# A change to a kernel

A Trainium2 kernel in raw Bass. Each change is traced through the code before it is run; then its result is given, and at the end why.

## The inputs

The reference program's inputs, by name, type and shape:

~~~text
x: float32 [2, 256, 128]
ctx_1024: float32 [2, 512, 128]
mask_BxS2_ff1: float32 [2, 512]
mask_SxS2_bk0: bool [256, 512]
mask_BxS2_ik1: int32 [2, 512]
L0_xattn_w_q: float32 [16, 128, 64]
L0_xattn_w_k: float32 [16, 128, 64]
L0_xattn_w_v: float32 [16, 128, 64]
L0_xattn_w_o: float32 [1024, 128]
L0_xattn_b_o: float32 [128]
L0_ffn_tile_sigs: float32 [8, 128]
L0_ffn_W: float32 [8, 128, 128]
L0_ffn_b: float32 [8, 128]
L1_xattn_Wq: float32 [128, 128]
L1_xattn_Wk: float32 [128, 128]
L1_xattn_Wv: float32 [128, 128]
L1_xattn_Wo: float32 [128, 128]
L1_ffn_Wq: float32 [128, 128]
L1_ffn_bq: float32 [128]
L1_ffn_Wk: float32 [128, 128]
L1_ffn_bk: float32 [128]
L1_ffn_Wv: float32 [128, 128]
L1_ffn_bv: float32 [128]
L1_ffn_Wo: float32 [128, 128]
L1_ffn_bo: float32 [128]
L1_ffn_ln1_g: float32 [128]
L1_ffn_ln1_b: float32 [128]
L1_ffn_ln2_g: float32 [128]
L1_ffn_ln2_b: float32 [128]
L1_ffn_gate_w: float32 [128, 8]
L1_ffn_gate_b: float32 [8]
L1_ffn_W1: float32 [8, 128, 512]
L1_ffn_b1: float32 [8, 512]
L1_ffn_W2: float32 [8, 512, 128]
L1_ffn_b2: float32 [8, 128]
L2_xattn_ln_gamma: float32 [128]
L2_xattn_ln_beta: float32 [128]
L2_xattn_w_q: float32 [128, 1024]
L2_xattn_w_kv: float32 [128, 2048]
L2_xattn_w_out: float32 [1024, 128]
L2_xattn_b_out: float32 [128]
L2_xattn_gate: float32 [1]
L2_ffn_weight: float32 [128, 128]
L2_ffn_bias: float32 [128]
L2_ffn_delta_w: float32 [128, 4]
L2_ffn_delta_act: float32 [1]
L3_xattn_Wq: float32 [128, 128]
L3_xattn_bq: float32 [128]
L3_xattn_Wk: float32 [128, 128]
L3_xattn_bk: float32 [128]
L3_xattn_Wv: float32 [128, 128]
L3_xattn_bv: float32 [128]
L3_ffn_attention_mask: float32 [4, 1, 512, 512]
L3_ffn_position_ids: int32 [4, 512]
L3_ffn_router_w: float32 [128, 1]
L3_ffn_router_b: float32 [1]
L3_ffn_wq: float32 [128, 128]
L3_ffn_wk: float32 [128, 128]
L3_ffn_wv: float32 [128, 128]
L3_ffn_wo: float32 [128, 128]
L3_ffn_w1: float32 [128, 512]
L3_ffn_w2: float32 [512, 128]
L3_ffn_ln1: float32 [128]
L3_ffn_ln2: float32 [128]
~~~

## The kernel

This version passes the check below. Parts that the changes do not touch are left out, as marked.

~~~python
from contextlib import ExitStack
import concourse.bass as bass
from concourse import mybir
F32 = mybir.dt.float32
F16 = mybir.dt.float16
BF16 = mybir.dt.bfloat16
I32 = mybir.dt.int32
U8 = mybir.dt.uint8
ALU = mybir.AluOpType
ACT = mybir.ActivationFunctionType
AX = mybir.AxisListType
P = 128
B, S, D = 2, 256, 128
SK = 512
NT = B * S // P
NC = B * SK // P
TOK = B * S
CTX = B * SK
H = 16
DH = 64
DN = 8
INNER = H * DH
# ... lines 23 to 31 left out
PARTS = ((0, 0), (1, 0), (0, 1))
SLOTS = 32
NSEL = int(0.125 * S) - 1
GS = B * SLOTS
# ... lines 36 to 38 left out
PPI = 2
# ... lines 40 to 45 left out
    def __init__(self, name, heads, keys, dv, mask=None, scale=1.0):
        self.name, self.heads, self.keys, self.dv = name, heads, keys, dv
        self.mask, self.scale = mask, scale
# ... lines 49 to 53 left out
L0X = Attention("L0x", H, SK, DH, mask="zero", scale=1.0 / DH)
L2X = Attention("L2x", H, SK, DH, scale=DH ** -0.5)
class Packed:
    def __init__(self, name, keys, mask=False, scale=1.0):
        self.name, self.keys, self.mask, self.scale = name, keys, mask, scale
# ... lines 59 to 86 left out
def build(nc, A, out):
    with ExitStack() as ctx:
        def sb(name, shape, dt=F32):
            return ctx.enter_context(nc.sbuf_tensor(name, shape, dt))
        named = {}
        def sem(name):
            if name not in named:
                named[name] = ctx.enter_context(nc.semaphore(name.replace(".", "_")))
            return named[name]
        bank = {b: ctx.enter_context(nc.psum_tensor(f"ps{b}", [P, 512], F32))[:] for b in ["S0", "S1", "O", "M"]}
        pairs = [ctx.enter_context(nc.psum_tensor(f"pspair{k}", [P, 2, 512], F32)) for k in range(2)]
        for k, b in enumerate(["S2", "S3", "T0", "T1"]):
            bank[b] = pairs[k // 2][:, k % 2, :]
        full = {b: sem(f"full_{b}") for b in bank}
        free = {b: sem(f"free_{b}") for b in bank}
        fills = {b: 0 for b in bank}
        at = {}
        def take(pe, name, b, times=1):
            at[name] = (b, fills[b])
            if fills[b]:
                pe.wait_ge(free[b], fills[b])
            fills[b] += times
            return bank[b]
        def filled(eng, name, n=0):
            b, k = at[name]
            eng.wait_ge(full[b], k + 1 + n)
            return bank[b]
        def emptied(eng, name, n=0):
            b, k = at[name]
            eng.wait_ge(free[b], k + 1 + n)
# ... lines 117 to 124 left out
        one = sb("one", [P, 1])
        minus_half = sb("minus_half", [P, NT])
        heads_of = sb("heads_of", [P, H])
        ident16 = sb("ident16", [P, P], F16)
        identb = sb("identb", [P, P], BF16)
        key_one = sb("key_one", [P, HG + 1])
        before = sb("before", [P, E, E])
        ctxT = sb("ctxT", [P, CTX])
        ctxTm = sb("ctxTm", [P, CTX])
        bigw = sb("bigw", [P, 4, INNER])
        Amat = sb("Amat", [P, H, D])
# ... lines 136 to 141 stand in the diff
        cmpE = O[:, 0, 0:NT * S // 2].bitcast(F16).rearrange("p (t j) -> p t j", t=NT)
        cmpA = O[:, 1, 0:NT * S // 2].bitcast(F16).rearrange("p (t j) -> p t j", t=NT)
        qm = O[:, 2, :].rearrange("p (h k) -> p h k", h=H)
        s3 = O[:, 3, 0:H * GS // 2].rearrange("p (k j) -> p k j", j=GS)
        p3 = Amat[:, 0:4, :].rearrange("p a c -> p (a c)").rearrange("p (k j) -> p k j", j=GS)
        p3T = Amat[:, 8:12, :]
        Ast = [sb(f"Ast{k}", [P, D]) for k in range(2)]
        Qst = [sb(f"Qst{k}", [P, 2 * TOK], F16) for k in range(2)]
        PP = sb("PP", [P, 8, SK])
        Pb = [PP[:, k, :] for k in range(4)]
        PT = [PP[:, 4 + k, :] for k in range(4)]
        PTH = [PT[k][:].bitcast(F16)[:, 0:SK] for k in range(4)]
        PTL = [PT[k][:].bitcast(F16)[:, SK:2 * SK] for k in range(4)]
        VH = V[:, 0:4, :].rearrange("p a c -> p (a c)").bitcast(F16).rearrange("p (k c) -> p k c", k=NC)
        VL = V[:, 4:8, :].rearrange("p a c -> p (a c)").bitcast(F16).rearrange("p (k c) -> p k c", k=NC)
        scores_m = sb("scores_m", [P, 4, SK])
        Sm = [scores_m[:, k, :] for k in range(4)]
        Zt = sb("Zt", [P, SK])
        HT16 = [O[:, 2 * k:2 * k + 2, :].rearrange("p a c -> p (a c)").bitcast(F16)
# ... lines 161 to 166 stand in the diff
        Z = sb("Z", [P, UPI])
        rZ = sb("rZ", [P, 2, UPH])
        ln_st = sb("ln_st", [P, NT, 6])
        ln_mv = sb("ln_mv", [P, NT, 2])
        ln_ve = sb("ln_ve", [P, NT])
        ln_rs = sb("ln_rs", [P, NT])
        XN = [sb(f"XN{k}", [P, NT, D]) for k in range(2)]
        XT = [sb(f"XT{k}", [P, TOK]) for k in range(2)]
        X16 = XT[1][:].bitcast(F16).rearrange("p (h t) -> p h t", h=2)
# ... lines 176 to 188 left out
        mask_in = sb("mask_in", [P, 2, SK], U8)
        mask_b = sb("mask_b", [P, 2, SK])
        mask_n = sb("mask_n", [P, 2, SK], BF16)
        mask_i = sb("mask_i", [P, CTX], I32)
# ... lines 193 to 207 left out
        earlier = sb("earlier", [P, 2, S])
# ... lines 209 to 213 left out
        amask = sb("amask", [P, NT, S])
# ... lines 215 to 225 left out
        count_w = sb("count_w", [P, 4], F16)
# ... lines 227 to 246 left out
        kT1 = sb("kT1", [P, CTX])
        qT1 = sb("qT1", [P, TOK])
        maskf = mask_b[:].rearrange("p q s -> p (q s)")
        KW = maskf.bitcast(F16)
        zero_m = [Zt[:].bitcast(BF16)[:, k * SK:(k + 1) * SK] for k in range(2)]
        P32 = [t[:].rearrange("p t d -> p (t d)") for t in (acc, y_sb)]
        Kst = [KW, Amat[:, 0:8, :].rearrange("p a c -> p (a c)").bitcast(F16)]
        K32 = tmp[:].rearrange("p t d -> p (t d)")
        minus16 = G[:, 0, 0, :].bitcast(F16)
        OT = [bigw[:, c // 2, c % 2 * TOK:(c % 2 + 1) * TOK] for c in range(6)] + [kT1[:, 0:TOK], kT1[:, TOK:2 * TOK]]
# ... lines 257 to 262 stand in the diff
        Kaug = scores_m[:].rearrange("p a c -> p (a c)").bitcast(F16).rearrange("p (g c) -> p g c", g=NG)
        Qm = [Ast[k][:].bitcast(F16) for k in range(2)]
        ON = O[:, 0, 0:NT * D].rearrange("p (t d) -> p t d", t=NT)
        Kaug1 = O[:, 2, :].bitcast(F16).rearrange("p (g c) -> p g c", g=NG)
        KX_of = {"L1x": Kaug, "L1f": Kaug1}
        Vaug = O[:, 1:3, :].rearrange("p a c -> p (a c)")[:, 0:NC * H * VR].rearrange("p (k h d) -> p k h d", k=NC, h=H)
        RSEL = O[:, 3, :].bitcast(F16).rearrange("p (s h x) -> p s h x", s=4, h=H)
        m16 = Amat[:, 8:10, :].rearrange("p a c -> p (a c)").bitcast(F16).rearrange("p (k q c) -> p k q c", k=2, q=2)
        maskT = Amat[:, 10:14, :].rearrange("p a c -> p (a c)").bitcast(BF16).rearrange("p (k q) -> p k q", k=SK // P)
# ... lines 272 to 286 left out
        colp = {n: cols[:, E * NF + k:E * NF + k + 1] for k, n in enumerate(COLS)}
        shortp, k0 = {}, 0
        for name, n in SHORT:
            shortp[name] = short[:, k0:k0 + n]
            k0 += n
        def wide(t):
# ... lines 293 to 298 stand in the diff
            if fills[b]:
                pe.wait_ge(free[b], fills[b])
            for _ in range(n):
                pe.matmul(bank[b], ident16[:], ident16[:].unsqueeze(1).broadcast_to([P, 4, P]), start=True, stop=True)
        def pe_ln(pe, name, src):
            ps = take(pe, f"{name}.xt", "M")
            for t in range(NT):
                pe.wait_ge(sem(f"{name}.xn"), t + 1)
                mm = pe.transpose(ps[:, t * P:(t + 1) * P], src[:, t, :], ident[:])
            mm.then_inc(full["M"], 1)
        def pe_first_keys(pe, a, src, load):
            pe.wait_ge(sem(load), 2 * 16)
            for b in range(B):
                pe_one(pe, f"{a.name}.K{b}", f"T{b}", bigw[:, 1, 0:P], src[:, b * SK:(b + 1) * SK])
        def pe_first_query(pe, a, xT):
            emptied(pe, f"{a.name}.xt")
            pe_one(pe, f"{a.name}.Q", "M", bigw[:, 0, 0:P], xT[:])
        def pe_wide_values(pe, L, parts, banks="S0 S1 S2 S3"):
            names = banks.split()
            if L == "L0":
                pe.wait_ge(sem("ld.L0v"), 16)
            else:
                pe.wait_ge(sem("ld.L2"), 2 * 16)
            for n in parts:
                b = names[n % len(names)]
                ps = take(pe, f"{L}.V{n}", b)
# ... lines 325 to 330 stand in the diff
            c, half = n // 2, n % 2
            pe_one(pe, f"L2.V{n}", b, ctxT[:, c * P:(c + 1) * P], bigw[:, 2, half * 512:(half + 1) * 512])
        def pe_attention(pe, a, KT, xT, last_v, W=None, load=None):
            n = a.name
            y = []
            at[f"{n}.proj"] = ("M", fills["M"])
            fills["M"] += a.per * (NPAIR - 1)
# ... lines 338 to 344 left out
            fills["O"] += a.units // UPH
            def reuse(name, k):
                b, base = at[name]
                if not isinstance(k, int) or base + k > 0:
                    pe.wait_ge(free[b], base + k)
# ... lines 350 to 358 stand in the diff
            def pair_scores(i, j):
                k, b, q = j // UPP, (j // UPH) % B, (j // 2) % 2
                if j % UPH == 0:
                    if isinstance(i, int) and i == 0 and k == 0:
                        for name in ("K0", "Q") if b == 0 else ("K1",):
                            emptied(pe, f"{n}.{name}")
                    elif b == 0:
                        emptied(pe, f"{n}.proj", a.per * (PPI * i + k) - 2)
                    else:
                        pe.wait_ge(sem(f"{n}.ksplit"), PPI * i + k)
                for hh in range(2):
                    reuse(f"{n}.S{(j + hh) % 4}", affine(i, j, UPI, 4))
                for m, (qpart, kpart) in enumerate(PARTS):
                    for hh in range(2):
                        r = slice(DH * hh, DH * hh + DH)
                        q0 = qpart * TOK + b * S + q * P
                        k0 = kpart * CTX + b * a.keys
                        mm = pe.matmul(bank[f"S{(j + hh) % 4}"][:], Qst[k][r, q0:q0 + P], Kst[k][r, k0:k0 + a.keys],
# ... lines 377 to 379 left out
            def turn(i, j):
# ... lines 381 to 385 left out
                for k in range(a.kt):
                    mm = pe.transpose(bank[f"T{j % 2}"][:, k * P:(k + 1) * P], Pb[j % 4][:, k * P:(k + 1) * P],
                                      ident[:])
                mm.then_inc(full[f"T{j % 2}"], 1)
            def values(i, j):
                if j % 2:
                    pe.wait_ge(sem(f"{n}.split"), affine(i, j, UPI, 2) + 1)
                else:
                    emptied(pe, f"{n}.T{j % 2}", affine(i, j, UPI, 2))
                b, col = (j // UPH) % B, (PPI * i + j // UPP) * P + (j % 2) * DH
                if j % UPH == 0:
                    reuse(f"{n}.O", i * GPI + j // UPH)
                for k in range(a.kt):
                    for m, (ppart, vpart) in enumerate(PARTS):
                        mm = pe.matmul(bank["O"][:, (j % UPH) * a.dv:(j % UPH + 1) * a.dv],
# ... lines 401 to 405 left out
            def out_turn(c):
# ... lines 407 to 410 left out
                mm.then_inc(full["M"], 1)
# ... lines 412 to 476 left out
        def repeat_k(pe, g, c, ps, done):
# ... lines 478 to 480 left out
            mm.then_inc(done, 1)
# ... lines 482 to 492 left out
        def pe_packed(pe, a, last_v):
            n, kt, rpi = a.name, a.kt, a.rpi
            KX = KX_of[n]
            def repeat_q(g, ps, done):
                for k in range(2):
                    mm = pe.matmul(ps[:], selector(k, g), q16[:, k * TOK:(k + 1) * TOK], start=(k == 0), stop=(k == 1))
                mm.then_inc(done, 1)
            def natural(nr, part):
# ... lines 501 to 506 left out
                for w in range(4 * s + 2 * part, 4 * s + 2 * part + 2):
                    ps, done = ring(pe, a, f"{n}.N{it}.{w}")
# ... lines 509 to 514 left out
                    mm.then_inc(done, 1)
# ... lines 516 to 521 left out
            def turn_max(it):
                ps, done = ring(pe, a, f"{n}.mT{it}")
# ... lines 524 to 526 left out
                mm.then_inc(done, 1)
# ... lines 528 to 563 left out
            def turn_out(g):
                ps, done = ring(pe, a, f"{n}.ot{g}")
# ... lines 566 to 568 left out
                mm.then_inc(done, 1)
            halves = 0 if a.mask else B * a.keys // 512
# ... lines 571 to 581 left out
            for r in range(-a.lead, a.rounds + 2):
# ... lines 583 to 598 left out
                if 1 <= g < NG and q < 2:
                    if q == 0:
                        ps, done = ring(pe, a, f"{n}.RQ{g}")
                        repeat_q(g, ps, done)
                    for c in range(halves):
                        if q == (c + 1) // halves:
                            ps, done = ring(pe, a, f"{n}.RK{g}.{c}")
# ... lines 606 to 611 left out
        def pe_out(pe, a, W, chunks):
# ... lines 613 to 629 left out
            mm.then_inc(full["M"], 1)
# ... lines 631 to 635 left out
        def pe_one(pe, name, b, lhs, rhs, parts=P):
            ps = take(pe, name, b)
            pe.matmul(ps[0:parts, 0:rhs.shape[-1]], lhs, rhs, start=True, stop=True).then_inc(full[b], 1)
        def pe_onehot_turn(pe, name):
# ... lines 640 to 643 left out
            mm.then_inc(full["M"], 1)
# ... lines 645 to 656 left out
            pe.wait_ge(sem("mask"), 1)
# ... lines 658 to 662 left out
        def pe_l0f(pe):
# ... lines 664 to 672 left out
            pe_tiles(pe, "L0f.sc", "M", lambda t: XT[1][:, t * P:(t + 1) * P], lambda t: signT[:], E)
            pe.wait_ge(sem("ld.L0f"), 3 * 16)
            for n in range(2 * NT):
# ... lines 676 to 681 left out
                half, t = n // NT, n % NT
# ... lines 683 to 725 left out
            pe_tiles(pe, "L1f.gate", "M", lambda t: XT[0][:, t * P:(t + 1) * P], lambda t: gate_w[:], E)
# ... lines 727 to 770 left out
        def pe_l2x(pe):
            pe_wide_values(pe, "L2", range(13, 2 * NC))
            pe.wait_ge(sem("L2.vsplit"), len(FILL))
# ... lines 774 to 789 left out
            pe_tiles(pe, "L2f.y", "M", lambda t: XT[0][:, t * P:(t + 1) * P], lambda t: sqT[:, 4, :], D)
# ... lines 791 to 820 left out
        def pe_l3f(pe):
# ... lines 822 to 864 left out
            pe.matmul(ps[:, 0:D], hnT[:].rearrange("p r s -> p (r s)"), l3w[:, 2, :], start=True, stop=True)\
                .then_inc(full["M"], 1)
            pe.wait_ge(sem("ld.amask"), 2 * 16)
# ... lines 868 to 905 left out
            for g in range(2):
# ... lines 907 to 913 left out
                if g == 0:
# ... lines 915 to 917 left out
                    mm.then_inc(full["M"], 1)
# ... lines 919 to 961 left out
            scatter = [take(pe, f"L3f.sc{b}", ("M", "S0")[b]) for b in range(B)]
            for k in range(2):
                for b in range(B):
                    r, t = slice(b * SLOTS, (b + 1) * SLOTS), 2 * b + k
                    mm = pe.matmul(scatter[b][:, k * P:(k + 1) * P], pickT[r, t * P:(t + 1) * P], o3[r, :],
                                   start=True, stop=True)
                    if k:
                        mm.then_inc(full[("M", "S0")[b]], 1)
        @block.tensor
        def _(pe):
            pe.wait_ge(sem("ident"), 3)
            spare(pe, "S0", 9)
            pe.wait_ge(sem("ld.ctx"), 16)
            for g in range(2):
                ps = take(pe, f"ctxT{g}", f"T{g}")
                for k in range(4):
                    mm = pe.transpose(ps[:, k * P:(k + 1) * P], ctx_in[:, 4 * g + k, :], ident[:])
                mm.then_inc(full[f"T{g}"], 1)
# ... lines 980 to 993 stand in the diff
            pe_l1x(pe)
            pe_l1f(pe)
            pe_l2x(pe)
            pe_l2f(pe)
            pe_l3x(pe)
            pe_l3f(pe)
        def act_copy(act, name, dst, n=512):
            ps = filled(act, name)
            nc.scalar.copy(dst, ps[:, 0:n]).then_inc(free_of(name), 1)
        def act_high(act, name, dst, bias=None, scale=1.0):
            ps = filled(act, name)
            src = ps[:] if len(dst.shape) == 2 else ps[:].rearrange("p (k d) -> p k d", d=dst.shape[-1])
            if bias is None:
                ins = nc.scalar.mul(dst, src, scale)
            else:
                ins = nc.scalar.activation(dst, src, ACT.Identity, bias=bias)
            ins.then_inc(sem(f"high_{at[name][0]}"), 1)
            highs[name] = high_count[at[name][0]] = high_count.get(at[name][0], 0) + 1
        def act_first_keys(act, a):
            for b in range(B):
                act_high(act, f"{a.name}.K{b}", Kst[0][:, b * SK:(b + 1) * SK])
        def act_first_query(act, a):
            act_high(act, f"{a.name}.Q", Qst[0][:, 0:TOK], scale=a.scale)
        def act_wide_values(act, L, parts):
            for n in parts:
                act_high(act, f"{L}.V{n}", VH[:, n // 2, (n % 2) * 512:(n % 2 + 1) * 512])
        def act_fill_value(act, n):
            k = FILL.index(n)
            ps = filled(act, f"L2.V{n}")
            if k >= len(V32):
                act.wait_ge(sem("L2.vsplit"), k - len(V32) + 1)
            nc.scalar.copy(V32[k % len(V32)], ps[:]).then_inc(free_of(f"L2.V{n}"), 1)
        def act_attention(act, a, last_mask=None):
            n = a.name
            def evac(i, j):
                ps = filled(act, f"{n}.T{j % 2}", affine(i, j, UPI, 2))
                if j % 2:
                    if not isinstance(i, int) or i * UPI + j >= 4:
                        act.wait_ge(sem(f"{n}.split"), affine(i, j, UPI, 2) - 1)
                    nc.scalar.copy(P32[j // 2 % 2], ps[:]).then_inc(free[f"T{j % 2}"], 1)
                    return
                nc.scalar.copy(PTH[j % 4][:, 0:a.keys], ps[:, 0:a.keys]).then_inc(sem(f"{n}.high"), 1)
            def exps(i, j):
# ... lines 1037 to 1045 left out
                src = Sm[j % 4] if a.mask else bank[f"S{j % 4}"]
# ... lines 1047 to 1049 left out
            def key_high(i, k):
                filled(act, f"{n}.proj", a.per * (PPI * i + k - 1))
                nc.scalar.copy(Kst[k][:, 0:SK], bank["M"][:]).then_inc(free["M"], 1)
            def key_rest(i, k):
                filled(act, f"{n}.proj", a.per * (PPI * i + k - 1) + 1)
                nc.scalar.copy(Kst[k][:, CTX:CTX + SK], bank["M"][:]).then_inc(free["M"], 1)
            def query_high(i, k):
                filled(act, f"{n}.proj", a.per * (PPI * i + k) - 2)
                nc.scalar.mul(Qst[k][:, 0:TOK], bank["M"][:], a.scale).then_inc(sem(f"{n}.qhigh"), 1)
            def key_whole(i, k):
                filled(act, f"{n}.proj", a.per * (PPI * i + k) - 1)
                if not (isinstance(i, int) and PPI * i + k < 2):
                    act.wait_ge(sem(f"{n}.ksplit"), PPI * i + k - 1)
                nc.scalar.copy(K32, bank["M"][:]).then_inc(free["M"], 1)
# ... lines 1064 to 1086 left out
        def act_packed(act, a):
            n, rpi = a.name, a.rpi
            KX = KX_of[n]
            halves = 0 if a.mask else B * a.keys // 512
# ... lines 1091 to 1104 left out
            for r in range(-a.lead, a.rounds + 2):
# ... lines 1106 to 1111 left out
                if 1 <= g < NG and q < 2:
                    if q == 0:
                        repeated_q(g)
                    for c in range(halves):
                        if q == (c + 1) // halves:
                            repeated_k(g, c)
                g, q = divmod(r, B * rpi)
                if q == 0 and 1 <= g <= NG:
# ... lines 1120 to 1122 left out
                    nc.scalar.copy(Osb, bank["O"][:]).then_inc(sem(f"{n}.out"), 1)
        def act_out(act, a, chunks):
            for c in range(0, chunks, 2):
                act_copy(act, f"{a.name}.oT{c}", OTN)
        def act_context_kv(act, name):
            for g in range(2):
                act_high(act, f"{name}.k{g}", KN[:, g * 512:(g + 1) * 512])
            for g in range(2):
                ps = filled(act, f"{name}.v{g}")
                nc.scalar.copy(Vaug[:, 4 * g:4 * g + 4, :, 0:DN].rearrange("p k h d -> p (k h) d"),
                               ps[:].rearrange("p (k d) -> p k d", d=DN)).then_inc(free_of(f"{name}.v{g}"), 1)
        def act_moe(act):
            act.wait_ge(sem("moe.centred"), 1)
            nc.scalar.activation(pr8[:], sc8[:], ACT.Exp).then_inc(sem("moe.exp"), 1)
            def gelus(i, k2):
                e = 2 * i + k2
                for k in range(NF + 1):
# ... lines 1140 to 1145 left out
                    if k:
# ... lines 1147 to 1149 left out
                        nc.scalar.copy(HT16[k2][:, 0, k - 1, :], Pb[k - 1][:]).then_inc(sem("moe.hhigh"), 1)
            gelus(0, 0)
            gelus(0, 1)
            with act.Fori(1, E // 2) as i:
                gelus(i, 0)
# ... lines 1155 to 1163 stand in the diff
            act_attention(act, L0X)
            act_copy(act, "L1x.wT", sqT[:, 0:4, :].rearrange("p k d -> p (k d)"))
            act_context_kv(act, "L1x")
            ps = filled(act, "L1x.mask")
            nc.scalar.copy(maskT.rearrange("p k q -> p (k q)"), ps.bitcast(BF16)).then_inc(free_of("L1x.mask"), 1)
            act.wait_ge(sem("ld.L0f"), 3 * 16)
            nc.scalar.sign(signs[:, 1, :], signs[:, 0, :]).then_inc(sem("L0f.sign"), 1)
            act_copy(act, "L0f.xt", XT[1][:])
# ... lines 1172 to 1180 left out
            act_wide_values(act, "L2", range(0, 2))
            act_fill_value(act, 2)
            act_copy(act, "L1x.xt", XT[0][:])
            act_fill_value(act, 3)
            act_high(act, "L1x.q", q16[:, 0:TOK], scale=float(DN) ** -0.5)
# ... lines 1186 to 1188 left out
            act_wide_values(act, "L2", range(9, 13))
            act.wait_ge(sem("L3f.angle"), 1)
            nc.scalar.activation(ang2[:], ang[:], ACT.Sin).then_inc(sem("L3f.trig"), 1)
            act_copy(act, "L1f.xt", XT[1][:])
            nc.scalar.activation(warm[:], one[:], ACT.Exp)
            act_high(act, "L1f.q", q16[:, 0:TOK], colp["L1_ffn_bq"])
            act_high(act, "L1f.k", KN[:, 0:TOK], colp["L1_ffn_bk"])
            act_packed(act, L1F)
            act_out(act, L1F, 1)
            act_copy(act, "L1g.xt", XT[0][:])
            act_moe(act)
            act_wide_values(act, "L2", range(13, 2 * NC))
            act.wait_ge(sem("L2.vsplit"), len(FILL))
            nc.scalar.activation(warm[:], one[:], ACT.Exp)
            act_first_keys(act, L2X)
            act_copy(act, "L2x.xt", XT[1][:])
# ... lines 1205 to 1226 left out
            for t in range(1, NT):
                ps = filled(act, f"L3x.t{t}")
                nc.scalar.copy(PTH[t][:], ps[:]).then_inc(sem("L3x.high"), 1)
# ... lines 1230 to 1234 left out
            nc.scalar.copy(G[:], ps[:, 0:NT * GS].rearrange("p (t s) -> p t s", t=NT).unsqueeze(2)
                           .broadcast_to([P, NT, 2, GS])).then_inc(free_of("L3f.g"), 1)
# ... lines 1237 to 1243 left out
            nc.scalar.copy(x_sel[:], ps[0:GS, 0:D]).then_inc(free_of("L3f.xsel"), 1)
            ps = filled(act, "L3f.pT")
            nc.scalar.copy(pickT, ps[0:GS, :]).then_inc(free_of("L3f.pT"), 1)
# ... lines 1247 to 1250 left out
        def _(dve):
# ... lines 1252 to 1272 left out
            def ln_gain(name, src, gain, add, dst, done, meanwhile=(), twice_normed=False):
# ... lines 1274 to 1281 left out
                dve.wait_ge(sem("ln.rstd"), LAYER_NORMS.index(name) + 1)
                for t in range(NT):
                    dve.scalar_tensor_tensor(out=dst[:, t, :], in0=tmp[:, t, :], scalar=ln_rs[:, t:t + 1],
                                             in1=add(t), op0=ALU.mult, op1=ALU.add).then_inc(sem(done), 1)
            def ln(name, src, dst, meanwhile=(), seen=False):
# ... lines 1287 to 1289 left out
                dve.wait_ge(sem("ln.rstd"), LAYER_NORMS.index(name) + 1)
                for t in range(NT):
                    dve.tensor_scalar(dst[:, t, :], src[:, t, :], ln_mv[:, t, 0:1], ln_rs[:, t:t + 1],
                                      ALU.subtract, ALU.mult).then_inc(sem(f"{name}.xn"), 1)
            def copy(name, dst, n=512):
                ps = filled(dve, name)
                dve.tensor_copy(dst, ps[:, 0:n]).then_inc(free_of(name), 1)
            def low(name, dst, high, bias=None, scale=None):
                ps = filled(dve, name)
                dve.wait_ge(sem(f"high_{at[name][0]}"), highs[name])
                src = ps[:] if len(dst.shape) == 2 else ps[:].rearrange("p (k d) -> p k d", d=dst.shape[-1])
                if bias is not None:
                    ins = dve.scalar_tensor_tensor(out=dst, in0=src, scalar=bias, in1=high, op0=ALU.add,
                                                   op1=ALU.subtract)
                elif scale is not None:
                    ins = dve.scalar_tensor_tensor(out=dst, in0=src, scalar=scale, in1=high, op0=ALU.mult,
                                                   op1=ALU.subtract)
                else:
                    ins = dve.tensor_tensor(dst, src, high, ALU.subtract)
                ins.then_inc(free_of(name), 1)
            def halves(high, rest, src):
                link(dve.tensor_copy(high, src))
                return dve.tensor_tensor(rest, src, high, ALU.subtract)
            def wide_low(L, n):
                cols_ = slice((n % 2) * 512, (n % 2 + 1) * 512)
# ... lines 1315 to 1329 left out
                ins.then_inc(sem("mask"), 1)
                dve.wait_ge(sem("mask"), 1)
            def attention(a):
# ... lines 1333 to 1352 left out
                def evac(i, j):
                    ps = bank[f"T{j % 2}"]
                    dve.wait_ge(sem(f"{n}.high"), affine(i, j, UPI, 2) + 1)
                    dve.tensor_tensor(PTL[j % 4][:, 0:a.keys], ps[:, 0:a.keys], PTH[j % 4][:, 0:a.keys],
                                      ALU.subtract).then_inc(free[f"T{j % 2}"], 1)
                def query_low(i, k):
                    dve.wait_ge(sem(f"{n}.qhigh"), PPI * i + k)
                    dve.scalar_tensor_tensor(out=Qst[k][:, TOK:2 * TOK], in0=bank["M"][:], scalar=a.scale,
                                             in1=Qst[k][:, 0:TOK], op0=ALU.mult, op1=ALU.subtract)\
                        .then_inc(free["M"], 1)
                def key_high(i, k):
                    ps = filled(dve, f"{n}.proj", a.per * (PPI * i + k - 1))
                    dve.tensor_copy(Kst[k][:, 0:SK], ps[:]).then_inc(sem(f"{n}.khigh"), 1)
                def key_low(i, k):
                    dve.wait_ge(sem(f"{n}.khigh"), PPI * i + k)
                    dve.tensor_tensor(Kst[k][:, CTX:CTX + SK], bank["M"][:], Kst[k][:, 0:SK], ALU.subtract)\
                        .then_inc(free["M"], 1)
# ... lines 1370 to 1375 left out
                def norm(i, g):
# ... lines 1377 to 1379 left out
                    dve.tensor_tensor(O[:, 2 * (g % B):2 * (g % B) + 2, bass.ds(col, P)]
# ... lines 1381 to 1384 left out
                                      .broadcast_to([P, 2, 2, DH]), ALU.mult).then_inc(free["O"], 1)
# ... lines 1386 to 1429 left out
            def packed(a, last=()):
# ... lines 1431 to 1444 left out
                def spread(it):
                    emptied(dve, f"{n}.N{it}.{4 * rpi - 1}")
                    link(dve.tensor_scalar(mq[:], nmx[:, it % 2, :], 1.0 / MSCALE, 60000.0, ALU.mult, ALU.min))
                    src = mq[:].rearrange("p (q j) -> p q j" if kt == 4 else "p (j q) -> p q j", q=2)
# ... lines 1449 to 1509 left out
            def l0f():
# ... lines 1511 to 1523 left out
                done = [0] * NT
                for pair in range(0, 2 * NT, 2):
                    if pair == NT:
                        copy_rows("L0f.cT")
                    for k in range(4):
                        for n in (pair, pair + 1):
                            half, t = n // NT, n % NT
# ... lines 1531 to 1534 left out
                            else:
                                dve.wait_ge(sem("dve_chain"), done[t])
# ... lines 1537 to 1572 left out
            def l1f():
# ... lines 1574 to 1592 left out
                halves(X16[:, 0, :], X16[:, 1, :], XT[0][:]).then_inc(sem("moe.x"), 1)
# ... lines 1594 to 1702 left out
            def l2f():
# ... lines 1704 to 1706 left out
                parts = [quantise(y_sb[:, 2 * b:2 * b + 2, :].rearrange("p t d -> p (t d)"),
# ... lines 1708 to 1722 left out
            def l3x():
                ln("L3x", X, XN[1], [lambda: l3x_v(1)])
                dve.wait_ge(sem("ld.mask_i"), 16)
# ... lines 1726 to 1735 left out
                for t in range(NT):
                    dve.wait_ge(sem("L3x.high" if t else "L3x.high0"), t or 1)
# ... lines 1738 to 1775 left out
            def l3_positions():
                dve.tensor_copy(rw_all[:], colp["L3_ffn_router_w"].broadcast_to([P, P])).then_inc(sem("L3f.rw"), 1)
# ... lines 1778 to 1795 left out
            def l3f():
# ... lines 1797 to 1829 left out
                dve.tensor_copy(hnT[:], ps[:, 0:GS].unsqueeze(1).broadcast_to([P, 2, GS])).then_inc(free_of("L3f.hT"), 1)
# ... lines 1831 to 1835 left out
                half = [GS, 2 * H, DN // 2]
# ... lines 1837 to 1856 left out
                for g in range(2):
                    ps = filled(dve, f"L3f.s{g}")
                    part, most = s3[:, 4 * g:4 * g + 4, :], mx3[:, 4 * g:4 * g + 4]
                    dve.tensor_tensor(part, ps[:, 0:4 * GS].rearrange("p (k j) -> p k j", j=GS),
                                      sel_m[:].unsqueeze(1).broadcast_to(four), ALU.add).then_inc(free_of(f"L3f.s{g}"), 1)
# ... lines 1862 to 1869 left out
                link(dve.tensor_tensor(rz3[:], mx3[:].unsqueeze(2).broadcast_to([P, H // 2, 2]),
                                       par[:].unsqueeze(1).broadcast_to([P, H // 2, 2]), ALU.mult))
# ... lines 1872 to 1875 left out
                for r in range(2):
                    ps = filled(dve, f"L3f.o.{r}")
                    dve.tensor_tensor(o3p[:].rearrange("p (k r h d) -> p k r h d", r=2, h=2, d=DN)[:, :, r],
                                      ps[:, 0:D // 2].rearrange("p (k h d) -> p k h d", h=2, d=DN),
                                      rz3[:].rearrange("p (k r) h -> p k r h", r=2)[:, :, r].unsqueeze(3)
                                      .broadcast_to([P, H // 4, 2, DN]), ALU.mult).then_inc(free_of(f"L3f.o.{r}"), 1)
# ... lines 1882 to 1908 left out
                        .then_inc(sem("L3f.added"), 1)
            dve.memset(minus_half[:], -0.5).then_inc(sem("half"), 1)
            dve.wait_ge(sem("ident"), 2)
            dve.tensor_copy(ident16[:], ident[:]).then_inc(sem("ident"), 1)
            link(dve.memset(small[:], 0.0))
# ... lines 1914 to 1925 stand in the diff
            first_query(L0X)
            for n in range(NC, NC + 4):
                wide_low("L0", n)
            mask_prep()
            for n in range(NC + 4, 2 * NC):
                wide_low("L0", n)
            attention(L0X)
            dve.wait_ge(sem("ld.rows"), 16 * len(ROWS))
            link(dve.tensor_tensor(X[:], X[:], wide(rowp["L0_xattn_b_o"]), ALU.add))
            for t in range(NT):
                ps = filled(dve, f"L0x.y{t}")
                dve.tensor_tensor(X[:, t, :], X[:, t, :], ps[:, 0:P], ALU.add).then_inc(free_of(f"L0x.y{t}"), 1)
            for t in range(NT):
                emptied(dve, f"L0x.y{t}")
# ... lines 1940 to 1947 left out
        def _(pool):
            def rstd(name):
                pool.wait_ge(sem("ln.var"), LAYER_NORMS.index(name) + 1)
                pool.tensor_tensor(ln_rs[:], ln_ve[:], minus_half[:], ALU.pow).then_inc(sem("ln.rstd"), 1)
            def pool_attention(a):
                n = a.name
                def split(i, j):
                    u2 = affine(i, j, UPI, 2)
                    emptied(pool, f"{n}.T1", u2)
                    pool.tensor_tensor(PTH[j % 4], P32[j // 2 % 2], one[:].broadcast_to([P, SK]), ALU.mult)\
                        .then_inc(sem(f"{n}.shigh"), 1)
                    pool.wait_ge(sem(f"{n}.shigh"), u2 + 1)
                    pool.tensor_tensor(PTL[j % 4], P32[j // 2 % 2], PTH[j % 4], ALU.subtract)\
                        .then_inc(sem(f"{n}.split"), 1)
                def split_keys(i, k):
                    emptied(pool, f"{n}.proj", a.per * (PPI * i + k) - 1)
                    pool.tensor_tensor(Kst[k][:, SK:2 * SK], K32, one[:].broadcast_to([P, SK]), ALU.mult)\
                        .then_inc(sem(f"{n}.kshigh"), 1)
                    pool.wait_ge(sem(f"{n}.kshigh"), PPI * i + k)
                    pool.tensor_tensor(Kst[k][:, CTX + SK:CTX + 2 * SK], K32, Kst[k][:, SK:2 * SK], ALU.subtract)\
                        .then_inc(sem(f"{n}.ksplit"), 1)
                def rounds(i, first, last):
                    for j in range(1, UPI, 2):
                        split(i, j)
# ... lines 1972 to 1974 left out
            def selectors():
                filled(pool, f"L0x.oT{NPAIR - 1}")
# ... lines 1977 to 1984 left out
                pool.tensor_copy(RSEL[:, 2, :, 0:DN], rows8).then_inc(sem("selq"), 1)
                pool.tensor_copy(RSEL[:, 2, :, DN:2 * DN], rows8).then_inc(sem("sel"), 1)
                pool.tensor_copy(RSEL[:, 3, :, 2 * DN:3 * DN], rows8).then_inc(sem("sel"), 1)
            pool.memset(ident[:], 0.0).then_inc(sem("ident"), 1)
# ... lines 1989 to 1996 stand in the diff
            pool.wait_ge(sem("consts"), 3)
            pool.affine_select(out=heads_of[:], in_=heads_of[:], compare_op=ALU.is_ge, fill=0.0, base=0,
                               pattern=[[-DN, H]], channel_multiplier=1).then_inc(sem("pconst"), 1)
            pool.affine_select(out=before[:], in_=before[:], compare_op=ALU.is_gt, fill=0.0, base=0,
# ... lines 2001 to 2009 left out
            pool.wait_ge(sem("pconst"), 4)
            pool.memset(slot_f[:, NSEL:SLOTS], -1.0).then_inc(sem("consts"), 1)
            pool.wait_ge(sem("consts"), 5)
            pool.memset(one[:], 1.0).then_inc(sem("consts"), 1)
# ... lines 2014 to 2019 stand in the diff
            rstd("L1x")
            for k, n in enumerate(FILL):
                half = slice(n % 2 * 512, (n % 2 + 1) * 512)
                emptied(pool, f"L2.V{n}")
                pool.tensor_tensor(VH[:, n // 2, half], V32[k % len(V32)], one[:].broadcast_to([P, 512]), ALU.mult)\
                    .then_inc(sem("L2.vhigh"), 1)
                pool.wait_ge(sem("L2.vhigh"), k + 1)
                pool.tensor_tensor(VL[:, n // 2, half], V32[k % len(V32)], VH[:, n // 2, half], ALU.subtract)\
                    .then_inc(sem("L2.vsplit"), 1)
            rstd("L1f")
            rstd("L1fn")
            def split_W2(i, k2, first):
                pool.wait_ge(sem(f"ld.W2_{k2}"), 16 * (i + 1))
                if not first:
                    filled(pool, f"moe.y{k2}", i - 1)
                src = W2[k2][:].rearrange("p k d -> p (k d)")
                pool.tensor_tensor(W2h[k2][:, 0, :], src, one[:].broadcast_to([P, NF * D]), ALU.mult)\
                    .then_inc(sem("moe.w2high"), 1)
                pool.wait_ge(sem("moe.w2high"), 2 * i + k2 + 1)
                pool.tensor_tensor(W2h[k2][:, 1, :], src, W2h[k2][:, 0, :], ALU.subtract)\
# ... lines 2040 to 2050 left out
            rstd("L1gn")
            rstd("L2b")
            pool_attention(L2X)
            rstd("L2fa")
            rstd("L3x")
            rstd("L3f")
# ... lines 2057 to 2060 left out
            pool.tensor_tensor(xw[:, :, 2:NXW], ang2[:], xw[:, :, 1:2].broadcast_to([P, NT, DN]), ALU.mult)\
# ... lines 2062 to 2065 left out
        def _(sp):
            tiles = "b (t p) d -> p (b t) d"
            sp.dma_start(X[:], A["x"].rearrange(tiles, p=P)).then_inc(sem("ld.x"), 16)
            sp.dma_start(ctx_in, A["ctx_1024"].rearrange(tiles, p=P)).then_inc(sem("ld.ctx"), 16)
            def head_weights(k, w, done):
                sp.dma_start(bigw[:, k, :].rearrange("p (h c) -> p h c", h=H),
                             A[f"L0_xattn_w_{w}"].rearrange("h d c -> d h c")).then_inc(sem(done), 16)
            head_weights(2, "v", "ld.L0v")
            sp.dma_start(maskf, A["mask_BxS2_ff1"].rearrange("b s -> (b s)").partition_broadcast(P))\
                .then_inc(sem("ld.mask"), 16)
            head_weights(1, "k", "ld.L0")
            head_weights(0, "q", "ld.L0")
            sp.dma_start(mask_in[:], A["mask_SxS2_bk0"].rearrange("(q p) s -> p q s", p=P)).then_inc(sem("ld.mask_in"), 16)
            sp.dma_start(bigw[:, 3, :].rearrange("p (c d) -> p c d", c=NPAIR),
                         A["L0_xattn_w_o"].rearrange("(c p) d -> p c d", p=P)).then_inc(sem("ld.L0wo"), 16)
            for name, n in ROWS:
                src = A[name] if n == 1 else A[name].rearrange("e d -> (e d)")
                sp.dma_start(rows[:, ROW_AT[name]:ROW_AT[name] + n, :].rearrange("p e d -> p (e d)"),
                             src.partition_broadcast(P)).then_inc(sem("ld.rows"), 16)
            sp.dma_start(vec[0:E * NF, :], A["L1_ffn_b1"].rearrange("e (k p) -> (e k) p", p=P)).then_inc(sem("ld.vec"), 16)
            for k, name in enumerate(COLS):
                src = A[name] if len(A[name].shape) == 1 else A[name].rearrange("d o -> (d o)")
                sp.dma_start(vec[E * NF + k:E * NF + k + 1, :], src.unsqueeze(0)).then_inc(sem("ld.vec"), 16)
            k0 = 0
            for name, n in SHORT:
                sp.dma_start(short[:, k0:k0 + n], A[name].partition_broadcast(P)).then_inc(sem("ld.short"), 16)
                k0 += n
            sp.dma_start(signs[:, 0, :], A["L0_ffn_tile_sigs"]).then_inc(sem("ld.L0f"), 16)
            sp.dma_start(route_b[:], A["L0_ffn_b"]).then_inc(sem("ld.L0f"), 16)
# ... lines 2095 to 2102 stand in the diff
            sp.dma_start(dexp[:, 0:4], A["L2_ffn_delta_w"]).then_inc(sem("ld.L2f"), 16)
# ... lines 2104 to 2112 stand in the diff
                sp.dma_start(l3w[:, k, :], A[f"L3_ffn_{w}"]).then_inc(sem("ld.L3f"), 16)
            sp.dma_start(l3wo[:], A["L3_ffn_wo"]).then_inc(sem("ld.L3f"), 16)
            sp.dma_start(l3w1[:], A["L3_ffn_w1"]).then_inc(sem("ld.L3f"), 16)
            sp.dma_start(l3w2[:], A["L3_ffn_w2"].rearrange("(k p) d -> p k d", p=P)).then_inc(sem("ld.L3f"), 16)
            def expert_W1(e, k2):
                sp.dma_start(W1[k2][:], A["L1_ffn_W1"][bass.ds(e, 1), :, :].rearrange("a d f -> d (a f)"))\
                    .then_inc(sem(f"ld.W1_{k2}"), 16)
            def expert_W2(e, k2):
                sp.dma_start(W2[k2][:], A["L1_ffn_W2"][bass.ds(e, 1), :, :].rearrange("a (k p) d -> p (a k) d", p=P))\
                    .then_inc(sem(f"ld.W2_{k2}"), 16)
            for k2 in range(2):
                expert_W1(k2, k2)
                expert_W2(k2, k2)
            filled(sp, "L0.V15")
            filled(sp, "L0x.proj", L0X.per * (NPAIR - 1) - 1)
            for k in range(4):
# ... lines 2129 to 2134 stand in the diff
                         A["L2_xattn_w_out"].rearrange("(c p) d -> p c d", p=P)).then_inc(sem("ld.L2wo"), 16)
            with sp.Fori(1, E // 2) as i:
                for k2 in range(2):
                    e = 2 * i + k2
                    sp.wait_ge(sem("moe.w1"), e - 1)
# ... lines 2140 to 2146 left out
NAMES = ["x", "ctx_1024", "mask_BxS2_ff1", "mask_SxS2_bk0", "mask_BxS2_ik1",
# ... lines 2148 to 2151 left out
         "L3_xattn_Wv", "L3_ffn_attention_mask", "L3_ffn_position_ids", "L3_ffn_wq", "L3_ffn_wk", "L3_ffn_wv",
# ... lines 2153 to 2169 left out
~~~

## The check

Each version is built for the chip and then run in the instruction-level simulator with its race detector on. The run must end, and the outputs must be finite and agree with the reference within bounds. A version can fail by a data race, a semaphore race, a deadlock, NaN or inf, wrong values, a read of memory that it has not written, or a refusal by the build. The simulator fills memory that was never written with NaN and refuses most reads of bytes that still belong to an earlier tile. The race detector takes semaphore waits and drains, with what follows from them, as order. Queue order serves between TensorE's matmuls and transposes, except in the row-tile case below; on another engine it does not order a compute instruction's write after an earlier compute instruction's read, whatever the distance. It also counts as data races, when nothing orders them, two engines on one PSUM bank and 32-partition quadrant, reads included; two matmuls from different row tiles of one tiling mode into one bank and quadrant; and two Pool instructions in which different Q7 cores both read or both write the same 16 partitions, the cores being counted from each operand's start partition. A wait on an engine's compute instruction covers its earlier compute instructions. Most reads of SBUF or PSUM bytes last written under another tensor's name are refused, padding included.

## Change 1, to the kernel above

~~~diff
--- before.py
+++ after.py
@@ -136,6 +136,7 @@
         V = sb("V", [P, NC, INNER])
         O = sb("Oall", [P, NT, INNER])
         row_b = V[:, 6, :]
+        ctxTm16 = ctxTm[:].bitcast(F16).rearrange("p (h c) -> p h c", h=2)
         VNH = ctxTm[:].bitcast(F16)[:, 0:CTX].rearrange("p (k d) -> p k d", k=NC)
         VNL = ctxTm[:].bitcast(F16)[:, CTX:2 * CTX].rearrange("p (k d) -> p k d", k=NC)
         ctx_in = V[:, NC - 1, :].rearrange("p (c d) -> p c d", c=NC)
@@ -161,6 +162,8 @@
                 .rearrange("p (h k t) -> p h k t", h=2, k=NF) for k in range(2)]
         W1h = [Sm[k].bitcast(F16).rearrange("p (h f) -> p h f", h=2) for k in range(2)]
         W2h = [Sm[2 + k].bitcast(F16).rearrange("p (h f) -> p h f", h=2) for k in range(2)]
+        ctx16 = scores_m[:, 0:2, :].rearrange("p a c -> p (a c)").bitcast(F16).rearrange("p (h c) -> p h c", h=2)
+        wv16 = scores_m[:, 2:4, :].rearrange("p a c -> p (a c)").bitcast(F16).rearrange("p (h c) -> p h c", h=2)
         q_x, q_b = Sm[0], Sm[1]
         mx = sb("mx", [P, 4])
         nm = sb("nm", [P, 4])
@@ -257,6 +260,8 @@
         FILL = (2, 3, 4, 5, 6, 7, 8)
         V32 = [t[:, k * 512:(k + 1) * 512] for t in (ctxTm, maskf) for k in range(2)]
         KN = kT1[:].bitcast(F16)
+        wk16 = mask_i[:].bitcast(F16).rearrange("p (h c) -> p h c", h=2)
+        wq16 = amask[:].rearrange("p t s -> p (t s)").bitcast(F16).rearrange("p (h c) -> p h c", h=2)
         q16 = qT1[:].bitcast(F16)
         route_w = Amat[:, 0:E, :]
         Qaug = [Qst[g // 2][:, (g % 2) * TOK:(g % 2 + 1) * TOK] for g in range(NG)]
@@ -293,6 +298,7 @@
             return t.unsqueeze(1).broadcast_to([P, NT, D])
         def pair(i, k):
             return i + k // PPI, k % PPI
+        L0_ORDER = (0, 1, 2, 4, 6, 3, 5, 7)
         highs, high_count = {}, {}
         block = ctx.enter_context(nc.Block())
         def spare(pe, b, n):
@@ -325,6 +331,16 @@
                 c, half = n // 2, n % 2
                 pe.matmul(ps[:], ctxT[:, c * P:(c + 1) * P], bigw[:, 2, half * 512:(half + 1) * 512],
                           start=True, stop=True).then_inc(full[b], 1)
+        def pe_half_values(pe, parts, first):
+            for k, n in enumerate(parts):
+                b = f"S{(first + k) % 4}"
+                c, half = n // 2, n % 2
+                ps = take(pe, f"L0.V{n}", b)
+                pe.wait_ge(sem("L0.vsplit"), half + 1)
+                for m, (cpart, wpart) in enumerate(PARTS):
+                    mm = pe.matmul(ps[:], ctx16[:, cpart, c * P:(c + 1) * P], wv16[:, wpart, half * 512:(half + 1) * 512],
+                                   start=(m == 0), stop=(m == 2))
+                mm.then_inc(full[b], 1)
         def out_chunk(j):
             return j - UPP if UPP <= j < UPP + NPAIR - 1 else None
         def pe_fill_value(pe, n, b):
@@ -350,9 +366,18 @@
             def project(what, i, k):
                 m = {"K0": 0, "rest": 1, "Q": a.per - 2, "K1": a.per - 1}[what]
                 reuse(f"{n}.proj", a.per * (PPI * i + k - 1) + m)
-                side, moving = {"Q": (0, xT[:]), "K1": (1, KT[:, SK:2 * SK])}.get(what, (1, KT[:, 0:SK]))
-                mm = pe.matmul(bank["M"][:], bigw[:, side, (PPI * i + k) * P:(PPI * i + k + 1) * P], moving, start=True,
-                               stop=(what != "rest"))
+                cols_ = slice((PPI * i + k) * P, (PPI * i + k + 1) * P)
+                keys = slice(SK, 2 * SK) if what == "K1" else slice(0, SK)
+                if a.mask and (what, i, k) != ("K0", 0, 1):
+                    if (i, k) == (0, 1):
+                        pe.wait_ge(sem("L0x.split"), 6 if what == "Q" else 4)
+                    for part, (wpart, cpart) in enumerate(PARTS):
+                        mm = pe.matmul(bank["M"][:], (wq16 if what == "Q" else wk16)[:, wpart, cols_],
+                                       X16[:, cpart, :] if what == "Q" else ctxTm16[:, cpart, keys],
+                                       start=(part == 0), stop=(part == 2 and what != "rest"))
+                else:
+                    mm = pe.matmul(bank["M"][:], bigw[:, 0 if what == "Q" else 1, cols_],
+                                   xT[:] if what == "Q" else KT[:, keys], start=True, stop=True)
                 if what == "rest":
                     mm = pe.matmul(bank["M"][:], minus16, Kst[k][:, 0:SK], start=False, stop=True)
                 mm.then_inc(full["M"], 1)
@@ -980,14 +1005,16 @@
             spare(pe, "S0", 2)
             pe_ln(pe, "L0x", XN[0])
             spare(pe, "S0", 2)
+            pe.wait_ge(sem("ctxT"), 2)
+            pe_wide_values(pe, "L0", L0_ORDER[0:2])
             for g in range(2):
                 emptied(pe, f"ctxT{g}")
-            pe_wide_values(pe, "L0", range(0, NC))
-            pe.wait_ge(sem("L0x.ctx"), 1)
-            pe_first_keys(pe, L0X, ctxTm, "ld.L0")
+            pe_half_values(pe, L0_ORDER[2:], 2)
+            pe.wait_ge(sem("L0x.ctx"), 2)
+            pe_first_keys(pe, L0X, kT1, "ld.L0")
             pe_first_query(pe, L0X, XT[0])
-            pe_wide_values(pe, "L0", range(NC, 2 * NC))
-            pe_attention(pe, L0X, ctxTm, XT[0], [f"L0.V{v}" for v in range(2 * NC)],
+            pe_half_values(pe, range(NC, 2 * NC), 0)
+            pe_attention(pe, L0X, kT1, XT[0], [f"L0.V{v}" for v in range(2 * NC)],
                          lambda c: bigw[:, 3, c * P:(c + 1) * P], "ld.L0wo")
             pe_l1x_kv(pe)
             pe_l0f(pe)
@@ -1155,9 +1182,14 @@
                 gelus(i, 1)
         @block.scalar
         def _(act):
-            act_copy(act, "ctxT0", ctxT[:, 0:512])
-            act_copy(act, "L0x.xt", XT[0][:])
-            act_wide_values(act, "L0", range(0, NC))
+            ps = filled(act, "ctxT0")
+            nc.scalar.copy(ctxT[:, 0:512], ps[:]).then_inc(sem("ctxT"), 1)
+            for g in range(2):
+                act_high(act, f"ctxT{g}", ctx16[:, 0, g * 512:(g + 1) * 512])
+            ps = filled(act, "L0x.xt")
+            nc.scalar.copy(XT[0][:], ps[:])
+            act_high(act, "L0x.xt", X16[:, 0, :])
+            act_wide_values(act, "L0", L0_ORDER)
             act_first_keys(act, L0X)
             act_first_query(act, L0X)
             act_wide_values(act, "L0", range(NC, 2 * NC))
@@ -1914,12 +1946,12 @@
             l3_constants()
             dve.wait_ge(sem("ld.x"), 16)
             ln("L0x", X, XN[0])
-            copy("ctxT1", ctxT[:, 512:1024])
-            emptied(dve, "ctxT0")
-            emptied(dve, "ctxT1")
-            dve.wait_ge(sem("ld.mask"), 16)
-            dve.tensor_tensor(ctxTm[:], ctxT[:], maskf, ALU.mult).then_inc(sem("L0x.ctx"), 1)
-            for n in range(NC):
+            ps = filled(dve, "ctxT1")
+            dve.tensor_copy(ctxT[:, 512:1024], ps[:]).then_inc(sem("ctxT"), 1)
+            for g in range(2):
+                low(f"ctxT{g}", ctx16[:, 1, g * 512:(g + 1) * 512], ctx16[:, 0, g * 512:(g + 1) * 512])
+            low("L0x.xt", X16[:, 1, :], X16[:, 0, :])
+            for n in L0_ORDER:
                 wide_low("L0", n)
             packed_constants()
             first_keys(L0X)
@@ -1989,8 +2021,6 @@
             pool.wait_ge(sem("ident"), 1)
             pool.affine_select(out=ident[:], in_=ident[:], compare_op=ALU.not_equal, fill=1.0, base=0,
                                pattern=[[-1, P]], channel_multiplier=1).then_inc(sem("ident"), 1)
-            pool.wait_ge(sem("half"), 1)
-            rstd("L0x")
             pool.memset(heads_of[:], float(DN) ** -0.5).then_inc(sem("consts"), 1)
             pool.memset(before[:], 1.0).then_inc(sem("consts"), 1)
             pool.memset(earlier[:], 1.0).then_inc(sem("consts"), 1)
@@ -2014,6 +2044,28 @@
             pool.memset(s_half[:], -0.5).then_inc(sem("pconst"), 1)
             pool.wait_ge(sem("pconst"), 5)
             pool.wait_ge(sem("consts"), 6)
+            pool.wait_ge(sem("half"), 1)
+            rstd("L0x")
+            def split(high, rest, src, name, done):
+                pool.tensor_tensor(high, src, one[:].broadcast_to([P, 512]), ALU.mult).then_inc(sem(f"{name}.phigh"), 1)
+                pool.wait_ge(sem(f"{name}.phigh"), done)
+                pool.tensor_tensor(rest, src, high, ALU.subtract).then_inc(sem(name), 1)
+            halves = [slice(b * 512, (b + 1) * 512) for b in range(2)]
+            pool.wait_ge(sem("ld.L0v"), 16)
+            for b, c in enumerate(halves):
+                split(wv16[:, 0, c], wv16[:, 1, c], bigw[:, 2, c], "L0.vsplit", b + 1)
+            pool.wait_ge(sem("ctxT"), 2)
+            pool.wait_ge(sem("ld.mask"), 16)
+            for c in halves:
+                pool.tensor_tensor(kT1[:, c], ctxT[:, c], maskf[:, c], ALU.mult).then_inc(sem("L0x.ctx"), 1)
+            pool.wait_ge(sem("L0x.ctx"), 2)
+            for b, c in enumerate(halves):
+                split(ctxTm16[:, 0, c], ctxTm16[:, 1, c], kT1[:, c], "L0x.split", b + 1)
+            pool.wait_ge(sem("ld.L0"), 2 * 16)
+            for b, c in enumerate(halves):
+                split(wk16[:, 0, c], wk16[:, 1, c], bigw[:, 1, c], "L0x.split", b + 3)
+            for b, c in enumerate(halves):
+                split(wq16[:, 0, c], wq16[:, 1, c], bigw[:, 0, c], "L0x.split", b + 5)
             pool_attention(L0X)
             rstd("L0f")
             selectors()
@@ -2095,8 +2147,6 @@
             for k, w in enumerate(("Wq", "Wk", "Wv", "Wo")):
                 sp.dma_start(sq[:, k, :], A[f"L1_xattn_{w}"]).then_inc(sem("ld.L1x"), 16)
                 sp.dma_start(sq[:, 4 + k, :], A[f"L1_ffn_{w}"]).then_inc(sem("ld.L1f"), 16)
-            sp.dma_start(mask_i[:], A["mask_BxS2_ik1"].rearrange("b s -> (b s)").partition_broadcast(P))\
-                .then_inc(sem("ld.mask_i"), 16)
             sp.dma_start(gate_w[:], A["L1_ffn_gate_w"]).then_inc(sem("ld.moe"), 16)
             sp.dma_start(b2w[:], A["L1_ffn_b2"]).then_inc(sem("ld.moe"), 16)
             sp.dma_start(sq[:, 8, :], A["L2_ffn_weight"]).then_inc(sem("ld.L2f"), 16)
@@ -2104,9 +2154,6 @@
             for k, w in enumerate(("Wq", "Wk", "Wv")):
                 sp.dma_start(sq[:, 10 + k, :], A[f"L3_xattn_{w}"]).then_inc(sem("ld.L3x"), 16)
             for b in range(B):
-                sp.dma_start(amask[:, 2 * b:2 * b + 2, :],
-                             A["L3_ffn_attention_mask"][b, 0, 0:S, 0:S].rearrange("(q p) s -> p q s", p=P))\
-                    .then_inc(sem("ld.amask"), 16)
                 sp.dma_start(pos_i[2 * b:2 * b + 2, :],
                              A["L3_ffn_position_ids"][b, 0:S].rearrange("(q p) -> q p", p=P)).then_inc(sem("ld.pos"), 16)
             for k, w in enumerate(("wq", "wk", "wv")):
@@ -2129,6 +2176,12 @@
                 filled(sp, f"L0x.S{k}", L0X.units // 4 - 1)
             sp.dma_start(route_w, A["L0_ffn_W"].rearrange("e d o -> d e o")).then_inc(sem("ld.L0f"), 16)
             filled(sp, "L0x.y3")
+            sp.dma_start(mask_i[:], A["mask_BxS2_ik1"].rearrange("b s -> (b s)").partition_broadcast(P))\
+                .then_inc(sem("ld.mask_i"), 16)
+            for b in range(B):
+                sp.dma_start(amask[:, 2 * b:2 * b + 2, :],
+                             A["L3_ffn_attention_mask"][b, 0, 0:S, 0:S].rearrange("(q p) s -> p q s", p=P))\
+                    .then_inc(sem("ld.amask"), 16)
             sp.dma_start(bigw[:, 1:3, :].rearrange("p k c -> p (k c)"), A["L2_xattn_w_kv"]).then_inc(sem("ld.L2"), 16)
             sp.dma_start(bigw[:, 0, :], A["L2_xattn_w_q"]).then_inc(sem("ld.L2"), 16)
             sp.dma_start(bigw[:, 3, :].rearrange("p (c d) -> p c d", c=NPAIR),
~~~

### Trace

1. The diff, hunk by hunk.
 - Views: `ctxTm16` over `ctxTm`; `ctx16` and `wv16` over `scores_m`; `wk16` over `mask_i`; `wq16` over `amask`. `L0_ORDER` is new.
 - PE: `pe_half_values` (banks S0 to S3, `L0.vsplit`); `project` takes three fp16 products per L0X projection and waits on `L0x.split`; the main order gains a wait on `ctxT`, and first keys come from `kT1`.
 - ACT: ctxT0 copy with `ctxT`, `act_high` on ctxT0 and ctxT1, XT[0] copy, `act_high` on `L0x.xt`.
 - DVE: ctxT1 copy with `ctxT`, then three `low` calls; the mask multiply leaves.
 - Pool: `rstd("L0x")` moves later; value, context and weight splits are added.
 - SP: the `mask_i` and `amask` loads move behind `filled(sp, "L0x.y3")`.

2. View sizes. `ctx16` takes 2 × 512 fp32 = 1024 words = 2048 fp16 = 2 halves of 1024, which is CTX = 1024. `wv16` has the same size over `scores_m[:, 2:4]`. `mask_i` has 1024 int32, giving 2 × 1024. `amask` is NT × S = 4 × 256 = 1024 fp32, giving 2 × 1024. INNER = 1024 matches. `X16` is 512 words, giving 2 × 512 = 2 × TOK. Shapes close, and no tensor is added.

3. `L0_ORDER` = (0,1,2,4,6,3,5,7). PE issues 0 and 1 through `pe_wide_values`, with banks `names[n % 4]` = S0, S1. Then `pe_half_values(L0_ORDER[2:], 2)` uses `(2 + k) % 4`: V2 on S2, V4 on S3, V6 on S0, V3 on S1, V5 on S2, V7 on S3. ACT and DVE walk the same `L0_ORDER`, so the per-bank high counts keep step with the fills. Values 8 to 15 start at S0 again. This closes.

4. ctxT as a semaphore. ACT increments it once after `ctxT[:, 0:512]`, DVE once after `ctxT[:, 512:1024]`, and both PE and Pool wait for 2, the full total. No waiter can pass on one increment alone, so the two producers cause no ambiguity.

5. The banks that hold the transposed context. PE fills `f"T{g}"`: ctxT0 in T0, ctxT1 in T1. Readers of T0: ACT's copy, ACT's `act_high`, then DVE's `low("ctxT0", ...)`, which has `dve.wait_ge(sem(f"high_{...}"), highs[name])`, so `high_T0` ≥ 1. The wait covers ACT's earlier copy too. T0 is ordered.
 Readers of T1: DVE's `ps = filled(dve, "ctxT1")` with `dve.tensor_copy(ctxT[:, 512:1024], ps[:])`, ACT's `act_high(act, "ctxT1", ...)`, and DVE's `low("ctxT1", ...)`.
 Question: what orders DVE's copy against ACT's `nc.scalar.mul` on T1? `act_high` does only `filled`, a wait on `full[T1]` ≥ 1, which PE supplies. The DVE copy does the same wait.

6. Indirect orders for that pair.
 - DVE to ACT: before `act_high` on ctxT1, ACT waits only `full[T0]` and `full[T1]`. PE reaches the ctxT1 transposes after `ident` ≥ 3 and `ld.ctx`. The DVE work behind `ident` is the `ident16` copy, long before the ctxT1 copy. Nothing on that path waits for `ctxT`.
 - ACT to DVE: before its copy DVE passes `ld.x` and `ln("L0x")`, which waits `ln.rstd` from Pool; Pool waits `ln.var`, `half` and its own constants. The first wait on an ACT result is `high_T0`, which stands after the copy.
 So the reads of T1 by ACT and by DVE, all 128 partitions, are unordered. The Trainium skill's PSUM page states that ScalarE-read with VectorE-read on one bank and quadrant raises `PSUM_COLLISION` and gives wrong data; the check counts reads too. The former code had only DVE read T1 here, through `copy("ctxT1", ...)`, so the new `act_high` brings the pair in.

7. Bank M for `L0x.xt`: ACT copies to XT[0] without an increment, then `act_high` raises `high_M`; DVE's `low` waits for it, then frees M. `pe_first_query` waits `emptied(L0x.xt)`, which covers XT[0] and X16. Ordered.

8. Pool's semaphore names. `split(..., "L0x.split", b + 1)`, with `b + 3` and `b + 5`, increments `sem("L0x.split")` six times. `pool_attention` for `n = "L0x"` increments `sem(f"{n}.split")`, and `sem` keys by name, so it is one semaphore.
 PE's `values` for odd j waits `sem(f"{n}.split")` ≥ `affine(i, j, UPI, 2) + 1`, which for i = 0, j = 1 is presumably 1. The six splits precede `pool_attention` on Pool, and PE's projection for (0, 1) waits for 6. From that point the odd-j waits run six ahead of the splits they stand for.
 PE can then read `PTH[1]` and `PTL[1]` before or while Pool writes them: another unordered pair, and perhaps bytes of `PP` not yet written. ACT's `evac` wait on `L0x.split` is also six ahead, so `P32` can be overwritten under Pool's split.
 The `phigh` names are separate: `L0x.split.phigh` reaches 6 by steps of 1, matching `done`.

9. Remaining places. `kT1` is written by Pool behind `ctxT` ≥ 2 and `ld.mask`; PE waits `L0x.ctx` ≥ 2. `ctxTm16` covers `ctxTm` after that. `wk16` and `wq16` wait for `ld.L0` ≥ 32. The removed mask loads come after `L0x.y3`, past the last projections that read `wk16` and `wq16`. `one` is written by Pool and `consts` ≥ 6 is waited before use. `wv16` lies in `Sm[2]` and `Sm[3]`; the L0X masking of scores overwrites it in lines left out, and whether PE's last value read is covered there cannot be seen.

10. Weighing. Two faults stand: T1 read by ACT and DVE with no order (step 6), met at the very start and on every schedule for a detector that follows semaphore order; and the shared name `L0x.split` (step 8), met later in the attention. The second could also show as an unwritten read, but the first comes earlier. The forecast is a data race, first on PSUM bank T1.

Verdict before the run: it fails with a data race (chance of passing: 3 in 100).

### Result

The version failed with a data race.

~~~text
PsumBankConflict: PSUM bank conflict (core 0): Activation READ(pspair1) and the earlier DVE READ(pspair1) both use PSUM bank 7, partitions 0-31, and nothing orders them: the earlier instruction is DVE instruction #33 and engine Activation is only synchronized with DVE instructions through #2.
Prior Instruction I-7154 : DVE TensorCopy wait:S[full_T1]>=1 out=[dt.float32@ctxT_set+512:[[1024, 128], [1, 512]]] in=[dt.float32@pspair1_set+512:[[1024, 128], [1, 512]]]  update:S[ctxT]++1
Current Instruction I-5726 : ACT Activation wait:S[full_T1]>=1 out=[dt.float16@scores_m_set+512:[[4096, 128], [1, 512]]] in=[dt.float32@pspair1_set+512:[[1024, 128], [1, 512]], 0, 1, 0] func=ActivationFunctionType.Identity  update:S[high_T1]++1
~~~

## Trying a fix

Step 6 found this pair: DVE's `TensorCopy` of `ctxT1` and ACT's `act_high` both wait only for `full_T1` >= 1 and read bank 7, on `pspair1`. ACT needs `ctxT` >= 2. Step 8's shared `L0x.split` is also mended, by counting those splits on `L0.vsplit`.

~~~diff
--- before.py
+++ after.py
@@ -371,5 +371,5 @@
                 if a.mask and (what, i, k) != ("K0", 0, 1):
                     if (i, k) == (0, 1):
-                        pe.wait_ge(sem("L0x.split"), 6 if what == "Q" else 4)
+                        pe.wait_ge(sem("L0.vsplit"), 8 if what == "Q" else 6)
                     for part, (wpart, cpart) in enumerate(PARTS):
                         mm = pe.matmul(bank["M"][:], (wq16 if what == "Q" else wk16)[:, wpart, cols_],
@@ -1185,4 +1185,5 @@
             ps = filled(act, "ctxT0")
             nc.scalar.copy(ctxT[:, 0:512], ps[:]).then_inc(sem("ctxT"), 1)
+            act.wait_ge(sem("ctxT"), 2)
             for g in range(2):
                 act_high(act, f"ctxT{g}", ctx16[:, 0, g * 512:(g + 1) * 512])
@@ -2061,10 +2062,10 @@
             pool.wait_ge(sem("L0x.ctx"), 2)
             for b, c in enumerate(halves):
-                split(ctxTm16[:, 0, c], ctxTm16[:, 1, c], kT1[:, c], "L0x.split", b + 1)
+                split(ctxTm16[:, 0, c], ctxTm16[:, 1, c], kT1[:, c], "L0.vsplit", b + 3)
             pool.wait_ge(sem("ld.L0"), 2 * 16)
             for b, c in enumerate(halves):
-                split(wk16[:, 0, c], wk16[:, 1, c], bigw[:, 1, c], "L0x.split", b + 3)
+                split(wk16[:, 0, c], wk16[:, 1, c], bigw[:, 1, c], "L0.vsplit", b + 5)
             for b, c in enumerate(halves):
-                split(wq16[:, 0, c], wq16[:, 1, c], bigw[:, 0, c], "L0x.split", b + 5)
+                split(wq16[:, 0, c], wq16[:, 1, c], bigw[:, 0, c], "L0.vsplit", b + 7)
             pool_attention(L0X)
             rstd("L0f")
~~~

`ctxT` reaches 2 only after DVE's copy, which needs nothing from ACT's high parts, so the wait orders the bank and closes no cycle. `L0.vsplit` runs to 8: two value, two context, two key and two query splits; the waits for 6 and 8 match, and `L0x.split` again counts attention only. No semaphore is added. The risk is a later fault in left-out lines, above all in reuse of `scores_m`, `mask_i` or `amask`. Chance of passing: 77 in 100.

The patched version passed the check.

The run confirms that the patched version passes; it was not run on a chip. The patch cures the T1 fault, but the wait stands before the whole loop, so the high part of `ctxT0`, in another bank, also waits for DVE's copy. That possible overlap is given up; a wait before `ctxT1` alone would do. The move of six counts to `L0.vsplit` was not tested alone, so the run does not prove the need for it.

## Why change 1 failed

The rule is the check's, and the Trainium skill's PSUM page gives it too: two engines on one bank and quadrant must be ordered, reads included. Before the change only DVE's `copy("ctxT1", ...)` read this fill of T1.

A chip is exposed as well: that page measured ScalarE-read against VectorE-read raising `PSUM_COLLISION`, mostly with wrong data, when the accesses overlap in time. Whether they overlap here was not run on a chip.

The trace in hindsight. The forecast was right, and for the reported cause: steps 5 and 6 hold and decide the case. Step 1 is too wide in one place: the test `(what, i, k) != ("K0", 0, 1)` keeps a single product for that L0X projection. Step 8's second fault is visible in the code: `sem` keys by name and `pool_attention` increments `f"{n}.split"`. The first run stopped before it, so its failure was not shown; the patched version counts those six increments on `L0.vsplit`, with PE waiting for 6 and 8, so it lacks the fault. Step 8's "presumably 1" guesses at `affine`, whose body is left out. Step 9's doubt about `wv16` being overwritten by masked scores rested on left-out lines; the patched version leaves those accesses as they were and passes in the simulator.

To carry over. When a change adds a second engine's read of a PSUM bank, check that something orders it against the other engine's accesses to the same bank and quadrants, reads included; a shared wait on the producer's fill does not order the two readers. When a helper takes a semaphore name, check whether other code builds the same name; if it does, every wait on that semaphore must allow for the increments of both.
